# A change to a kernel

A Trainium2 kernel in raw Bass. Each change is traced through the code before it is run; then its result is given, and at the end why.

## The inputs

From the reference program:

~~~python
kernel_name = 'mk_adj_ffn_d2_adj_r2_2b304d'
~~~

The reference program's inputs, by name, type and shape:

~~~text
x: float32 [8192, 128]
adj: int32 [8192, 8192]
L0_gnn_W: float32 [128, 128]
L0_gnn_a: float32 [256, 1]
L0_ffn_W_gat: float32 [128, 16]
L0_ffn_att_src: float32 [4, 4]
L0_ffn_att_dst: float32 [4, 4]
L0_ffn_b_gat: float32 [16]
L0_ffn_ln_gamma: float32 [16]
L0_ffn_ln_beta: float32 [16]
L0_ffn_W1: float32 [4, 128, 256]
L0_ffn_b1: float32 [4, 256]
L0_ffn_W2: float32 [4, 256, 128]
L0_ffn_b2: float32 [4, 128]
L0_ffn_edge_index: int32 [2, 524288]
L1_gnn_W1: float32 [128, 128]
L1_gnn_b1: float32 [128]
L1_gnn_W2: float32 [128, 128]
L1_gnn_Ww: float32 [1, 128]
L1_gnn_bw: float32 [1]
L1_ffn_router_w: float32 [8, 128]
L1_ffn_w1: float32 [8, 341, 128]
L1_ffn_w2: float32 [8, 128, 341]
L1_ffn_w3: float32 [8, 341, 128]
~~~

## The kernel

This version passes the check below. Parts that the changes do not touch are left out, as marked.

~~~python
import math
from contextlib import ExitStack
import concourse.bass as bass
from concourse import mybir
ALU = mybir.AluOpType
ACT = mybir.ActivationFunctionType
AX = mybir.AxisListType
F32 = mybir.dt.float32
BF16 = mybir.dt.bfloat16
I32 = mybir.dt.int32
U16 = mybir.dt.uint16
U8 = mybir.dt.uint8
# ... lines 13 to 26 left out
class Chain:
    def __init__(self, eng, sem):
        self.eng, self.sem, self.n = eng, sem, 0
    def __call__(self, ins):
        self.n += 1
        ins.then_inc(self.sem, 1)
        self.eng.wait_ge(self.sem, self.n)
class Phase:
# ... lines 35 to 48 left out
    def sem(self, name):
        sem = self.nc.alloc_semaphore(f"{self.tag}_{name}")
        self.taken.append(sem.num)
        return sem
    def sems(self, *names):
        return [self.sem(n) for n in names]
# ... lines 55 to 78 left out
def project_edges(nc, ident, x, X, W_gat, att_src, att_dst, XT, tab, tab_out, rows):
# ... lines 80 to 86 left out
    with Phase(nc, "pj1") as ph:
# ... lines 88 to 97 left out
        x_in = [ph.sem(f"x_in{q}") for q in range(Q)]
# ... lines 99 to 189 left out
def sort_and_project(nc, ident, edge_index, N, rec, plan, ctl, repeat,
# ... lines 191 to 206 left out
    with Phase(nc, "sort") as ph:
# ... lines 208 to 214 left out
        with Phase(nc, "pack") as pk:
# ... lines 216 to 269 left out
            raw_in = [pk.sem(f"raw_in{k}") for k in range(NR)]
            pk_out = [pk.sem(f"pk_out{k}") for k in range(2)]
# ... lines 272 to 283 left out
            x_in = [pk.sem(f"x_in{k}") for k in range(4)]
            h_out = [pk.sem(f"h_out{k}") for k in range(2)]
# ... lines 286 to 591 left out
        with Phase(nc, "bucket") as pb:
# ... lines 593 to 616 left out
            raw_in = [pb.sem(f"raw_in{k}") for k in range(NRB)]
            pk_out = [pb.sem(f"pk_out{k}") for k in range(2)]
# ... lines 619 to 626 left out
            with nc.Block() as block:
# ... lines 628 to 660 left out
                def _(sp):
# ... lines 662 to 667 left out
                    with sp.Fori(0, fills) as i:
                        sp.dma_start(slots[:, bass.ds(i * (FILL * NF), FILL * NF), :], empty[:]).then_inc(fill_out, 16)
                    groups = sp.value_load(ctl[0:1, 2:3], min_val=1, max_val=CE // GB)
                    with sp.Fori(0, groups) as i:
                        sp.wait_ge(placed, i + 1)
                        sp.sem_inc(passed, 1)
                        sp.dma_start(plan[:, bass.ds(i * GB, GB), :], recs[:, bass.ds(i * GB, GB), :]).then_inc(plan_out, 16)
# ... lines 675 to 682 left out
                def _(dve):
# ... lines 684 to 689 left out
                    def hots(out, i):
                        return nc.vector.tensor_tensor(out, tile_no[:], partB[:, bass.ds(i * GB, GB)].unsqueeze(1).to_broadcast([P, NF, GB]), ALU.is_equal)
# ... lines 692 to 711 left out
                    with dve.Fori(0, groups) as i:
                        step = LoopSteps(dve, dve_step, first + 8 + i * EDGE)
                        cols = bass.ds(i * GB, GB)
# ... lines 715 to 731 left out
                    with dve.Fori(0, same_groups) as i:
                        for b in range(2):
                            dve.wait_ge(same_counted, 2 * i + b + 1)
                            cols = bass.ds(i * GC + b * HC, GC)
# ... lines 736 to 759 left out
                    pack(range(FIRST))
                    pe.wait_ge(held_ok, 1)
                    nc.tensor.matmul(BASE[:, 0, 0:NF], tri[:], held[:], start=True, stop=True)
                    nc.tensor.matmul(BASE[:, 1, 0:NF], ones[:], held[:], start=True, stop=True).then_inc(base_ok, 1)
                    pack(range(FIRST, UNITS))
                    with pe.Fori(0, same_groups) as i:
                        for b in range(2):
                            pe.wait_ge(same_hot, 2 * i + b + 1)
                            for c in range(GC):
                                ins = nc.tensor.matmul(HISTC[:, 0:NF], OPC[b][:, :, c], OFC[b][:, :, c], start=False, stop=False, skip_group_check=True)
                            ins.then_inc(same_counted, 1)
                    nc.tensor.matmul(HISTC[:, 0:NF], zero[:], zero[:, 0:NF], start=False, stop=True, skip_group_check=True).then_inc(same_ok, 1)
def scatter_records(nc, pool, ph, rec, plan, ctl):
    HC = 8
    GROUP = 2 * HC
    LAST = rec.shape[0] - 1
    ahead = ph.sbuf("ahead", [P, GROUP, 3], I32)
    part = [ph.sbuf(f"part{h}", [P, HC, 3], I32) for h in range(2)]
    ahead_in, copied, passed = ph.sem("ahead_in"), ph.sem("part_copied"), ph.sem("scat_passed")
    scat = [ph.sem(f"scat{h}") for h in range(2)]
    groups = pool.value_load(ctl[0:1, 0:1], min_val=2, max_val=(plan.shape[1] - GROUP) // GROUP)
    pool.dma_start(ahead[:], plan[:, 0:GROUP, :]).then_inc(ahead_in, 16)
    def group(i):
        pool.wait_ge(ahead_in, i * 16 + 16)
        pool.sem_inc(passed, 1)
        for h in range(2):
            if not isinstance(i, int):
                pool.wait_ge(scat[h], i * (16 * HC))
                pool.sem_inc(passed, 1)
            nc.gpsimd.tensor_copy(part[h][:], ahead[:, h * HC:(h + 1) * HC, :]).then_inc(copied, 1)
            pool.wait_ge(copied, 2 * i + h + 1)
            pool.sem_inc(passed, 1)
            if h:
                pool.dma_start(ahead[:], plan[:, bass.ds((i + 1) * GROUP, GROUP), :]).then_inc(ahead_in, 16)
            for c in range(HC):
                pool.indirect_dma_start(rec, bass.IndirectOffsetOnAxis(ap=part[h][:, c, 2:3], axis=0),
                                        part[h][:, c, 0:2], None, bounds_check=LAST, oob_is_err=False).then_inc(scat[h], 16)
    group(0)
    with pool.Fori(1, groups) as i:
        group(i)
    scattered = pool.snap(groups * (16 * HC))
    loaded = pool.snap(groups * 16 + 16)
    for h in range(2):
        pool.wait_ge(scat[h], scattered)
        pool.sem_inc(passed, 1)
    pool.wait_ge(ahead_in, loaded)
    pool.sem_inc(passed, 1)
def one_hots_across(nc, off_hot, part_hot, value, off, part, NF, GC):
    return (nc.vector.tensor_tensor(off_hot[:], value[:, 0:NF, :], off.unsqueeze(1).to_broadcast([P, NF, GC]), ALU.is_equal),
            nc.vector.tensor_tensor(part_hot[:], value[:], part.unsqueeze(1).to_broadcast([P, P, GC]), ALU.is_equal))
def top_two(nc, step, score, left, sel, best, free):
    NE = score.shape[2]
    T = score.shape[1]
    src = score
    for k in range(2):
        step(nc.vector.tensor_reduce(best[:, k, :], src, AX.X, ALU.max))
        step(nc.vector.tensor_tensor(sel[k], src, best[:, k, :].unsqueeze(2).to_broadcast([P, T, NE]), ALU.is_equal))
        step(nc.vector.memset(free, 1.0))
        for e in range(NE):
            step(nc.vector.tensor_tensor(sel[k][:, :, e], sel[k][:, :, e], free, ALU.mult))
            if e < NE - 1:
                step(nc.vector.tensor_tensor(free, free, sel[k][:, :, e], ALU.subtract))
        if k == 0:
            step(nc.vector.scalar_tensor_tensor(out=left, in0=sel[0], scalar=-LOW, in1=score, op0=ALU.mult, op1=ALU.add))
            src = left
def edge_gates(nc, ident, rec, tab, tab_out, rows, ctl, repeat, b_gat, ln_gamma, ln_beta, G, XT, W1, b1, W2, b2, y, YB, y_in):
    N, TW = tab.shape
    NE = G.shape[2]
    HE = b_gat.shape[0]
    NH = HE // NE
    T = N // P
    VW = NH + HE
    CK = 16
    RG = T // CK
    MOST = rec.shape[0] // (P * T)
    rv = rec.rearrange("(p c) k -> p c k", p=P)
    D, HID = W1.shape[1], W1.shape[2]
    K = HID // P
    NG = N // BANK
    GQ = BANK // P
# ... lines 840 to 845 stand in the diff
        near = ph.sbuf("near", [P, T, 3 * NH], BF16)
        ext = ph.sbuf("ext", [P, 2 * NH])
        levels = ph.sbuf("levels", [1, 1], I32)
        offs = ph.sbuf("offs", [1, 1], I32)
        shift = ph.sbuf("shift", [P, 1])
        agg = ph.sbuf("agg", [P, T, HE])
        todo = ph.sbuf("todo", [P, T, NH])
        lastrow = ph.sbuf("lastrow", [P, TW])
        par = ph.sbuf("par", [P, 3, HE])
        RC = [ph.sbuf(f"RC{k}", [P, CK, 2], I32) for k in range(RG)]
        rc_in = [ph.sem(f"rc_in{k}") for k in range(RG)]
        with Phase(nc, "pre") as pp:
            rest = pp.sbuf("rest", [P, T, NH])
            col = pp.sbuf("col", [2 * NH, 1])
            diag = pp.sbuf("diag", [2 * NH, 2 * NH])
            one8 = pp.sbuf("one8", [2 * NH, P])
            lev = pp.sbuf("lev", [1, NH + 1])
            PS = pp.psum("ps", [P, 2, BANK])
            dve_step, ext_ok, turned, diag_ok, all_ok = pp.sems("dve_step", "ext_ok", "turned", "diag_ok", "all_ok")
            with nc.Block() as block:
                @block.sync
                def _(sp):
                    sp.dma_start(RC[0][:], rv[:, 0:CK, :]).then_inc(rc_in[0], 16)
                @block.vector
                def _(dve):
                    step = Chain(dve, dve_step)
                    step(nc.vector.tensor_reduce(ext[:, 0:NH], a_src.rearrange("p t h -> p h t"), AX.X, ALU.max))
                    step(nc.vector.tensor_reduce(ext[:, NH:2 * NH], a_src.rearrange("p t h -> p h t"), AX.X, ALU.min))
                    step(nc.vector.tensor_scalar(ext[:, NH:2 * NH], ext[:, NH:2 * NH], -1.0, None, ALU.mult))
                    step(nc.vector.memset(one8[:], 1.0))
                    dve.sem_inc(ext_ok, 1)
                    step(nc.vector.tensor_copy(near[:, :, 0:NH], a_dst))
                    step(nc.vector.tensor_tensor(rest[:], a_dst, near[:, :, 0:NH], ALU.subtract))
                    step(nc.vector.tensor_copy(near[:, :, NH:2 * NH], rest[:]))
                    dve.wait_ge(turned, 1)
                    step(nc.vector.tensor_reduce(col[:], PS[0:2 * NH, 0, 0:P], AX.X, ALU.max))
                    step(nc.vector.tensor_scalar(diag[:], ident[0:2 * NH, 0:2 * NH], col[:], None, ALU.mult))
                    dve.sem_inc(diag_ok, 1)
                    step(nc.vector.tensor_tensor(rest[:], rest[:], near[:, :, NH:2 * NH], ALU.subtract))
                    step(nc.vector.tensor_copy(near[:, :, 2 * NH:3 * NH], rest[:]))
                    step(nc.vector.memset(agg[:], 0.0))
                    step(nc.vector.memset(todo[:], 1.0))
                    step(nc.vector.memset(shift[:], LEVEL))
                    step(nc.vector.memset(offs[:], 0))
                    dve.wait_ge(all_ok, 1)
                    step(nc.vector.tensor_copy(ext[:], PS[:, 1, 0:2 * NH]))
                    step(nc.vector.tensor_tensor(lev[:, 0:NH], ext[0:1, 0:NH], ext[0:1, NH:2 * NH], ALU.add))
                    step(nc.vector.tensor_reduce(lev[:, NH:NH + 1], lev[:, 0:NH], AX.X, ALU.max))
                    step(nc.vector.tensor_scalar(lev[:, NH:NH + 1], lev[:, NH:NH + 1], 1.0, 1.0 / LEVEL, ALU.add, ALU.mult))
                    step(nc.vector.tensor_scalar(lev[:, NH:NH + 1], lev[:, NH:NH + 1], 1.0, float(MOST_LEVELS), ALU.add, ALU.min))
                    step(nc.vector.tensor_copy(levels[:], lev[:, NH:NH + 1]))
                @block.tensor
                def _(pe):
                    pe.wait_ge(ext_ok, 1)
                    nc.tensor.transpose(PS[0:2 * NH, 0, 0:P], ext[:], ident[:]).then_inc(turned, 1)
                    pe.wait_ge(diag_ok, 1)
                    nc.tensor.matmul(PS[:, 1, 0:2 * NH], one8[:], diag[:], start=True, stop=True).then_inc(all_ok, 1)
        with Phase(nc, "edges") as pr:
            GT = [pr.sbuf(f"GT{k}", [P, CK, TW]) for k in range(RG)]
            node_no = pr.sbuf("node_no", [P, P])
            identB = pr.sbuf("identB", [P, P], BF16)
            OH = [pr.sbuf(f"OH{k}", [P, CK, P], BF16) for k in range(RG)]
            OHT = pr.sbuf("OHT", [P, CK, P], BF16)
            VP = pr.sbuf("VP", [P, CK, 3, VW], BF16)
            df = pr.sbuf("df", [P, CK])
            adv = pr.sbuf("adv", [P, CK, NH])
            lim = pr.sbuf("lim", [P, CK, NH])
            most = pr.sbuf("most", [P, CK, NH])
            lg = pr.sbuf("lg", [P, CK, NH])
            z = pr.sbuf("z", [P, CK, NH])
            val = pr.sbuf("val", [P, CK, VW])
            rem = pr.sbuf("rem", [P, CK, VW])
            red = [pr.sbuf(f"red{k}", [P, HK, VW]) for k in range(2)]
            acc = pr.sbuf("acc", [P, T, VW])
            nz = pr.sbuf("nz", [P, T, 2, NH])
            ny = pr.sbuf("ny", [P, 2, T, NH])
            den = pr.sbuf("den", [P, T, NH])
            good = pr.sbuf("good", [P, T, NH])
            A = YB[2][:].rearrange("p e (c w) -> p (e c w)", c=4).rearrange("p (k t e) -> p k t e", k=2, t=T)
            b2f = YB[3][:, 0, :].rearrange("p (e d) -> p e d", e=NE)
            b2lo = YB[3][:, 1:3, :].rearrange("p k (e d) -> p k e d", e=NE)
            up = pr.sbuf("up", [P, NE, HID])
            down = pr.sbuf("down", [P, NE, K, D])
            b1col = pr.sbuf("b1col", [P, NE, K])
            b2part = pr.sbuf("b2part", [P, NE, D], BF16)
            b2s = pr.sbuf("b2s", [P, NE, GQ, D], BF16)
            oneB = pr.sbuf("oneB", [P, P], BF16)
            HH = [[YB[0][:, b * K + k, :] for k in range(K)] for b in range(2)]
            YS = [YB[1][:, e, :] for e in range(NE)]
            HP = pr.psum("hp", [P, K, BANK])
            YP = pr.psum("yp", [P, BANK])
            TB = [pr.psum(f"tb{h}", [P, HK * P], BF16) for h in range(2)]
            LK = pr.psum("lk", [P, BANK])
            OUT = [pr.psum(f"out{h}", [P, BANK]) for h in range(2)]
            level_ok, oh_ok, turned, oht_ok, lk_ok, lk_read, z_ok, w_ok, gt_read, vp_ok, sc_ok, acc_ok = pr.sems(
                "level_ok", "oh_ok", "turned", "oht_ok", "lk_ok", "lk_read", "z_ok", "w_ok", "gt_read", "vp_ok", "sc_ok", "acc_ok")
            dve_step, node_ok, node_exp, passed, counted, last_in, id_ok = pr.sems(
                "dve_step", "node_ok", "node_exp", "passed", "counted", "last_in", "id_ok")
# ... lines 944 to 950 stand in the diff
                return eng.value_load(ctl[0:1, 1:2], min_val=LEAD + 1, max_val=MOST)
            def levels_of(eng):
                return eng.value_load(levels[0:1, 0:1], min_val=1, max_val=MOST_LEVELS)
            def begin(eng, l):
                eng.wait_ge(level_ok, l + 1)
                eng.sem_inc(passed, 1)
                return eng.value_load(offs[0:1, 0:1], min_val=0, max_val=far)
            with nc.Block() as block:
                @block.sync
                def _(sp):
                    def load(first, g, k):
                        sp.wait_ge(gt_read, k + 1)
                        sp.sem_inc(passed, 1)
                        sp.dma_start(RC[g][:], rv[:, first, :]).then_inc(rc_in[g], 16)
                    sp.wait_ge(b2_clear, 1)
                    for r in range(NB2):
                        sp.dma_start(b2f[32 * r:32 * r + 1, :, :], b2.rearrange("(o e) d -> o e d", o=1)).then_inc(b2_in, 16)
                    sp.dma_start(up[:], W1.rearrange("e c h -> c e h")).then_inc(w_in, 16)
                    for k in range(K):
                        sp.dma_start(down[:, :, k, :], W2[:, k * P:(k + 1) * P, :].rearrange("e h c -> h e c")).then_inc(w_in, 16)
                    for e in range(NE):
                        for k in range(K):
                            sp.dma_start(b1col[:, e, k:k + 1], b1[e, k * P:(k + 1) * P].rearrange("(h o) -> h o", o=1)).then_inc(w_in, 16)
                    sp.wait_ge(tab_out, 16)
                    sp.dma_start(lastrow[:], tab[N - 1:N, :].to_broadcast([P, TW])).then_inc(last_in, 16)
                    for k, v in enumerate((b_gat, ln_gamma, ln_beta)):
                        sp.dma_start(par[:, k, :], v.rearrange("(o c) -> o c", o=1).to_broadcast([P, HE])).then_inc(last_in, 16)
                    before = sp.value_load(ctl[0:1, 5:6], min_val=LEAD, max_val=MOST - 1)
                    n = levels_of(sp)
                    with sp.Fori(0, n) as l:
                        off = begin(sp, l)
                        with sp.Fori(0, before) as r:
                            for g in range(RG):
                                load(bass.ds(r * T + (g + 1) * CK, CK), (g + 1) % RG, (off + r) * RG + g + 1)
                        end = off + before
                        for g in range(RG - 1):
                            load(bass.ds(before * T + (g + 1) * CK, CK), g + 1, end * RG + g + 1)
                        load(slice(0, CK), 0, end * RG + RG)
                    total = begin(sp, n)
                    sp.wait_ge(rc_in[0], total * 16 + 16)
                    sp.sem_inc(passed, 1)
                @block.gpsimd
                def _(pool):
                    nc.gpsimd.iota(node_no[:], pattern=[[1, P]], base=0, channel_multiplier=0,
                                   allow_small_or_imprecise_dtypes=True).then_inc(counted, 1)
                    pool.wait_ge(tab_out, 16)
                    rounds = rounds_of(pool)
                    n = levels_of(pool)
                    with pool.Fori(0, n) as l:
                        off = begin(pool, l)
                        with pool.Fori(0, rounds) as r:
                            for g in range(RG):
                                pool.wait_ge(gt_read, (off + r) * RG + g + 1)
                                pool.sem_inc(passed, 1)
# ... lines 1005 to 1012 stand in the diff
                    step = LoopSteps(dve, dve_step)
                    now = step.now
                    nc.vector.memset(b2f, 0.0).then_inc(b2_clear, 1)
                    nc.vector.tensor_copy(identB[:], ident[:]).then_inc(id_ok, 1)
                    now(nc.vector.memset(acc[:], 0.0))
                    dve.sem_inc(gt_read, RG)
                    dve.sem_inc(lk_read, 1)
                    dve.sem_inc(acc_ok, 1)
                    dve.sem_inc(level_ok, 1)
                    def one_hots(g):
                        now(nc.vector.tensor_copy(df[:], RC[g][:, :, 0]))
                        now(nc.vector.tensor_tensor(OH[g][:], node_no[:].unsqueeze(1).to_broadcast([P, CK, P]),
                                                    df[:].unsqueeze(2).to_broadcast([P, CK, P]), ALU.is_equal))
                        dve.sem_inc(oh_ok, 1)
                    def gather_sums(g, seen):
                        dve.wait_ge(sc_ok, seen)
                        dve.sem_inc(passed, 1)
                        for h in range(2):
                            o = g * CK + h * HK
                            now(nc.vector.tensor_reduce(red[h][:], OUT[h][:, 0:HK * 3 * VW].rearrange("p (c k v) -> p c v k", c=HK, k=3), AX.X, ALU.add))
                            now(nc.vector.tensor_tensor(acc[:, o:o + HK, :], acc[:, o:o + HK, :], red[h][:], ALU.add))
                        dve.sem_inc(acc_ok, 1)
                    dve.wait_ge(counted, 1)
                    dve.wait_ge(rc_in[0], 16)
                    one_hots(0)
                    dve.wait_ge(b2_in, 16 * NB2)
                    now(nc.vector.tensor_copy(b2part[:], b2f))
                    now(nc.vector.tensor_tensor(b2lo[:, 0], b2f, b2part[:], ALU.subtract))
                    step(nc.vector.tensor_copy(b2part[32:64], b2lo[32:64, 0]))
                    now(nc.vector.tensor_copy(b2part[64:P], b2lo[64:P, 0]))
                    now(nc.vector.tensor_tensor(b2lo[64:P, 1], b2lo[64:P, 0], b2part[64:P], ALU.subtract))
                    now(nc.vector.tensor_copy(b2part[64:P], b2lo[64:P, 1]))
                    now(nc.vector.tensor_copy(b2s[:], b2part[:].unsqueeze(2).to_broadcast([P, NE, GQ, D])))
                    now(nc.vector.memset(oneB[:], 1.0))
                    dve.sem_inc(b2_ok, 1)
                    assert step.n == START, step.n
                    def heads(x):
                        return x.rearrange("p c (h e) -> p c h e", h=NH)
                    def over(x):
                        return x.unsqueeze(3).to_broadcast([P, x.shape[1], NH, NE])
                    def among(x, n):
                        return x.unsqueeze(1).to_broadcast([P, n, x.shape[1]])
                    n = levels_of(dve)
                    with dve.Fori(0, n) as l:
                        off = begin(dve, l)
                        step = LoopSteps(dve, dve_step, START + off * (RG * IN_CHUNK) + l * (AHEAD + AT_END))
                        now = step.now
                        dve.wait_ge(last_in, 64)
                        now(nc.vector.tensor_tensor(nz[:, :, 0, :], a_src, a_dst, ALU.add))
                        now(nc.vector.tensor_tensor(nz[:, :, 1, :], a_dst, among(lastrow[:, HE:HE + NH], T), ALU.add))
                        now(nc.vector.tensor_tensor(ny[:, 0], a_dst, among(ext[:, 0:NH], T), ALU.add))
                        now(nc.vector.scalar_tensor_tensor(out=ny[:, 1], in0=ny[:, 0], scalar=0.2, in1=ny[:, 0], op0=ALU.mult, op1=ALU.max))
                        now(nc.vector.scalar_tensor_tensor(out=nz[:], in0=nz[:], scalar=0.2, in1=nz[:], op0=ALU.mult, op1=ALU.max))
                        now(nc.vector.tensor_scalar(ny[:, 1], ny[:, 1], shift[:], None, ALU.subtract))
                        now(nc.vector.tensor_tensor(nz[:], nz[:], ny[:, 1].unsqueeze(2).to_broadcast([P, T, 2, NH]), ALU.subtract))
                        now(nc.vector.tensor_scalar(nz[:], nz[:], LEVEL, None, ALU.min))
                        dve.sem_inc(node_ok, 1)
                        dve.wait_ge(node_exp, l + 1)
                        dve.sem_inc(passed, 1)
                        own, twin = nz[:, :, 0, :], nz[:, :, 1, :]
                        now(nc.vector.tensor_tensor(twin, twin, repeat[:].unsqueeze(2).to_broadcast([P, T, NH]), ALU.mult))
                        now(nc.vector.tensor_tensor(den[:], own, twin, ALU.add))
                        now(nc.vector.tensor_tensor(heads(A[:, 0]), heads(rows[:, :, 0:HE]), over(own), ALU.mult))
                        now(nc.vector.tensor_tensor(heads(A[:, 1]), over(twin), heads(among(lastrow[:, 0:HE], T)), ALU.mult))
                        now(nc.vector.tensor_tensor(A[:, 0], A[:, 0], A[:, 1], ALU.add))
                        assert step.n == AHEAD, step.n
                        dve.sem_inc(passed, 1)
                        with dve.Fori(0, rounds) as r:
                            step = LoopSteps(dve, dve_step, START + AHEAD + (off + r) * (RG * IN_CHUNK) + l * (AHEAD + AT_END))
                            now = step.now
                            for g in range(RG):
                                k = (off + r) * RG + g
                                dve.wait_ge(lk_ok, k + 2)
                                dve.sem_inc(passed, 1)
                                now(nc.vector.tensor_reduce(adv[:], LK[:, 0:CK * 3 * NH].rearrange("p (c k h) -> p c h k", c=CK, k=3), AX.X, ALU.add))
                                dve.sem_inc(lk_read, 1)
# ... lines 1089 to 1096 stand in the diff
                                now(nc.vector.tensor_scalar(z[:], z[:], LEVEL, None, ALU.min))
                                dve.sem_inc(z_ok, 1)
                                dve.wait_ge(rc_in[(g + 1) % RG], (off + r) * 16 + (16 if g + 1 < RG else 32))
                                dve.sem_inc(passed, 1)
                                one_hots((g + 1) % RG)
                                dve.wait_ge(w_ok, k + 1)
                                dve.sem_inc(passed, 1)
                                now(nc.vector.tensor_tensor(heads(val[:, :, NH:VW]), heads(GT[g][:, :, 0:HE]), over(val[:, :, 0:NH]), ALU.mult))
                                dve.sem_inc(gt_read, 1)
                                now(nc.vector.tensor_copy(VP[:, :, 0, :], val[:]))
                                now(nc.vector.tensor_tensor(rem[:], val[:], VP[:, :, 0, :], ALU.subtract))
                                now(nc.vector.tensor_copy(VP[:, :, 1, :], rem[:]))
                                now(nc.vector.tensor_tensor(rem[:], rem[:], VP[:, :, 1, :], ALU.subtract))
                                now(nc.vector.tensor_copy(VP[:, :, 2, :], rem[:]))
                                dve.sem_inc(vp_ok, 1)
                                gather_sums(g, k + 1)
                            assert step.n == RG * IN_CHUNK, step.n
                        end = off + rounds
                        step = LoopSteps(dve, dve_step, START + AHEAD + end * (RG * IN_CHUNK) + l * (AHEAD + AT_END))
                        now = step.now
                        now(nc.vector.tensor_tensor(den[:], den[:], acc[:, :, 0:NH], ALU.add))
                        now(nc.vector.scalar_tensor_tensor(out=good[:], in0=den[:], scalar=0.5, in1=todo[:], op0=ALU.is_gt, op1=ALU.mult))
                        now(nc.vector.tensor_tensor(todo[:], todo[:], good[:], ALU.subtract))
                        now(nc.vector.tensor_scalar(den[:], den[:], 1e-16, None, ALU.add))
                        now(nc.vector.reciprocal(den[:], den[:]))
                        now(nc.vector.tensor_tensor(den[:], den[:], good[:], ALU.mult))
                        now(nc.vector.tensor_tensor(A[:, 0], A[:, 0], acc[:, :, NH:VW], ALU.add))
                        now(nc.vector.tensor_tensor(heads(A[:, 0]), heads(A[:, 0]), over(den[:]), ALU.mult))
                        now(nc.vector.tensor_tensor(agg[:], agg[:], A[:, 0], ALU.add))
                        now(nc.vector.tensor_scalar(shift[:], shift[:], LEVEL, None, ALU.add))
                        dve.sem_inc(passed, 1)
                        now(nc.vector.tensor_tensor(offs[:], offs[:], ctl[0:1, 1:2], ALU.add))
                        now(nc.vector.memset(acc[:], 0.0))
                        dve.sem_inc(level_ok, 1)
                        assert step.n == AT_END, step.n
                @block.scalar
                def _(act):
                    rounds = rounds_of(act)
                    for e in range(NE):
                        act.sem_inc(y_out[e], 16)
                    act.sem_inc(hid_ok, K)
                    act.sem_inc(y_used, 1)
                    act.sem_inc(oht_ok, 2)
                    def turned_hots(k):
                        act.wait_ge(lk_ok, k + 1)
                        act.sem_inc(passed, 1)
                        for h in range(2):
                            act.wait_ge(turned, k * 2 + h + 1)
                            act.sem_inc(passed, 1)
                            nc.scalar.copy(OHT[:, h * HK:(h + 1) * HK, :].rearrange("p c e -> p (c e)"), TB[h][:]).then_inc(oht_ok, 1)
                    def weights_of(k):
                        act.wait_ge(z_ok, k + 1)
                        act.sem_inc(passed, 1)
                        nc.scalar.activation(val[:, :, 0:NH], z[:], ACT.Exp).then_inc(w_ok, 1)
                    def hidden(u, e):
                        for k in range(K):
                            act.wait_ge(h_ok, u * K + k + 1)
                            act.sem_inc(passed, 1)
                            nc.scalar.activation(HH[e % 2][k], HP[:, k, :], ACT.Gelu, bias=b1col[:, e, k:k + 1]).then_inc(hid_ok, 1)
                    def leave(l, q, u, e):
                        act.wait_ge(y_ok, u + 1)
                        act.sem_inc(passed, 1)
                        act.wait_ge(y_out[e], (l * NG + q) * 16 + 16)
                        act.sem_inc(passed, 1)
                        nc.scalar.copy(YS[e], YP[:]).then_inc(y_used, 1)
                        act.wait_ge(y_used, u + 2)
                        act.sem_inc(passed, 1)
                        act.dma_start(y[q * NE + e + 1], YS[e]).then_inc(y_out[e], 16)
                    act.wait_ge(w_in, 16 * (1 + K + NE * K))
                    n = levels_of(act)
                    with act.Fori(0, n) as l:
                        off = begin(act, l)
                        act.wait_ge(node_ok, l + 1)
                        act.sem_inc(passed, 1)
                        nc.scalar.activation(nz[:], nz[:], ACT.Exp).then_inc(node_exp, 1)
                        with act.Fori(0, LEAD) as r:
                            for g in range(RG):
                                k, q = (off + r) * RG + g, r * RG + g
                                u = (l * NG + q) * NE
                                hidden(u, 0)
# ... lines 1177 to 1183 left out
                        with act.Fori(LEAD, rounds) as r:
                            for g in range(RG):
                                k = (off + r) * RG + g
# ... lines 1187 to 1193 left out
                def _(pe):
                    def hidden(u, e):
                        for k in range(K):
                            pe.wait_ge(hid_ok, u * K + k + 1)
                            pe.sem_inc(passed, 1)
                            nc.tensor.matmul(HP[:, k, :], up[:, e, k * P:(k + 1) * P], XT[:, bass.ds(slab[0] * GQ, GQ), :],
# ... lines 1200 to 1211 left out
                    def look_up(k, g):
# ... lines 1213 to 1222 left out
                        for h in range(2):
                            pe.wait_ge(oht_ok, k * 2 + h + 3)
                            pe.sem_inc(passed, 1)
                            for c in range(h * HK, (h + 1) * HK):
                                ins = nc.tensor.matmul(LK[:, c * 3 * NH:(c + 1) * 3 * NH], OHT[:, c, :], near[:, g * CK + c, :], start=True, stop=True)
                        ins.then_inc(lk_ok, 1)
                    def scatter(k, g):
# ... lines 1230 to 1233 left out
                        for c in range(CK):
# ... lines 1235 to 1244 left out
                    with pe.Fori(0, n) as l:
                        off = begin(pe, l)
                        with pe.Fori(0, LEAD) as r:
                            for g in range(RG):
                                k, q = (off + r) * RG + g, r * RG + g
# ... lines 1250 to 1259 left out
                        with pe.Fori(LEAD, rounds) as r:
                            for g in range(RG):
                                k = (off + r) * RG + g
# ... lines 1263 to 1306 left out
class LoopSteps:
    def __init__(self, eng, sem, base=0):
        self.eng, self.sem, self.base, self.n = eng, sem, base, 0
    def __call__(self, ins):
        self.n += 1
        ins.then_inc(self.sem, 1)
        return self.base + self.n
    def now(self, ins):
        self.eng.wait_ge(self.sem, self(ins))
def attend_leaky(nc, adj, adjT, H, WD, srow, scol, dcol, low, levels, prop, ident, packed_adj, weights, beside):
# ... lines 1317 to 1341 left out
    with Phase(nc, "at0") as ph:
# ... lines 1343 to 1365 left out
        start_ok, sum_ok, sum_out, mean_ok, mean_out, dve_step, passed = ph.sems(
            "start_ok", "sum_ok", "sum_out", "mean_ok", "mean_out", "dve_step", "passed")
# ... lines 1368 to 1371 left out
        in_b = [ph.sem(f"in{b}") for b in range(NR)]
        stored = [ph.sem(f"stored{b}") for b in range(2)]
# ... lines 1374 to 1388 left out
        with nc.Block() as block:
# ... lines 1390 to 1393 left out
            def _(sp):
                def row(i):
                    return srow[bass.ds(i * R, R), :].rearrange("(o c) k -> o (c k)", o=1).to_broadcast([P, R])
# ... lines 1397 to 1472 left out
            def _(dve):
# ... lines 1474 to 1524 left out
                def body(l, i, q, e):
                    step = LoopSteps(dve, dve_step, START + AT_LEVEL + l * (AT_LEVEL + (NB + 1) * IN_BODY) + i * IN_BODY)
                    for v in range(V):
# ... lines 1528 to 1537 left out
                        if v == PROJECT + 3:
                            finish(step, e, bass.ds(i * RT, RT))
# ... lines 1540 to 1614 left out
def attend_route(nc, ident, adjT, X, F, row_w, dcol, low, levels, router_w, slots, tiles):
# ... lines 1616 to 1630 left out
    with Phase(nc, "at1") as ph:
# ... lines 1632 to 1673 left out
        used, fin, dve_step, ev_ok, exp_ok, left_ok, part_ok, split_ok, passed = ph.sems(
            "used", "fin", "dve_step", "ev_ok", "exp_ok", "left_ok", "part_ok", "split_ok", "passed")
        var_ok, sqrt_ok, y_ok, y2_ok, turned, t_out, l_ok, ex_ok, soft_ok, both_ok, rank_ok, routed = ph.sems(
            "var_ok", "sqrt_ok", "y_ok", "y2_ok", "turned", "t_out", "l_ok", "ex_ok", "soft_ok", "both_ok", "rank_ok", "routed")
        table_step = ph.sem("table_step")
        dest_ok, sent, all_sent, rw_in, r_ok, r_out, made, pool_step, count_ok, zeroed = ph.sems(
            "dest_ok", "sent", "all_sent", "rw_in", "r_ok", "r_out", "made", "pool_step", "count_ok", "zeroed")
        in_b = [ph.sem(f"in{b}") for b in range(NBUF)]
        scat = [ph.sem(f"scat{g}") for g in range(GB)]
# ... lines 1683 to 1693 left out
        with nc.Block() as block:
            @block.sync
            def _(sp):
# ... lines 1697 to 1709 left out
                for e in range(NE):
                    n = sp.value_load(cnti[0:1, 0, e:e + 1], min_val=0, max_val=N)
                    sp.dma_start(slots[bass.ds(n + e * REGION, BANK), :].rearrange("(p q) c -> p q c", q=4), zero[:]).then_inc(zeroed, 16)
                sp.wait_ge(zeroed, 16 * (NE + 1))
            @block.gpsimd
            def _(pool):
# ... lines 1716 to 1731 left out
                def body(l, i, q):
                    for g in range(GB):
# ... lines 1734 to 1737 left out
                        for k in range(2):
                            for x in range(QT):
                                pool.indirect_dma_start(slots, bass.IndirectOffsetOnAxis(ap=dest[g][:, k, x:x + 1], axis=0),
# ... lines 1741 to 1828 left out
            def _(dve):
# ... lines 1830 to 1865 left out
                def finish(step, i, q, g, x):
                    t = bass.ds((GB * i + g) * QT + x, 1)
# ... lines 1868 to 1886 left out
                def route(step, i, q, g):
# ... lines 1888 to 1890 left out
                    def line(x):
                        return X[:, bass.ds((GB * i + g) * QT + x, 1), :].rearrange("p a d -> p (a d)")
# ... lines 1893 to 1911 left out
                    own = ids[:, bass.ds((GB * i + g) * QT, QT)]
# ... lines 1913 to 1986 left out
def experts(nc, tag, X, XT, G, hidden, up, down, gate=None, b1=None, b2=None, gates=None, out=None):
# ... lines 1988 to 1995 left out
    with Phase(nc, tag) as ph:
# ... lines 1997 to 2005 left out
        gates_in = ph.sem("gates_in")
        n_in = 0 if gate is not None else NE * K + 1
        with nc.Block() as block:
# ... lines 2009 to 2022 left out
            def _(pe):
                def hidden_part(g, e, k):
# ... lines 2025 to 2028 left out
                    for s, w in enumerate([up] if gate is None else [up, gate]):
                        ins = nc.tensor.matmul(HP[0:n, u % 2, s, :], w[:, e, o:o + n], XT[:, bass.ds(g * GT, GT), :], start=True, stop=True)
# ... lines 2031 to 2071 left out
            def _(dve):
# ... lines 2073 to 2077 left out
                def add(g, e, gx, ex):
# ... lines 2079 to 2081 left out
                    for q in range(GT):
                        t = bass.ds(gx * GT + q, 1)
# ... lines 2084 to 2101 left out
def experts_routed(nc, ident, X, F, hidden, weights, slots, tiles, y, out):
# ... lines 2103 to 2115 left out
    with Phase(nc, "ex1") as ph:
# ... lines 2117 to 2123 left out
        to = [ph.sbuf(f"to{b}", [P, GT], I32) for b in range(B)]
# ... lines 2125 to 2128 left out
        turned, xs_ok, h_ok, silu_ok, hid_ok, y_ok, ys_ok, meta_ok, passed, x_out = ph.sems(
            "turned", "xs_ok", "h_ok", "silu_ok", "hid_ok", "y_ok", "ys_ok", "meta_ok", "passed", "x_out")
        sl_in = [ph.sem(f"sl_in{b}") for b in range(B)]
        wb_in = [ph.sem(f"wb_in{b}") for b in range(B)]
        y_out = [ph.sem(f"y_out{b}") for b in range(B)]
        z_in = [ph.sem(f"z_in{q}") for q in range(NQ)]
        added, sent = ph.sems("added", "sent")
        with nc.Block() as block:
            @block.sync
            def _(sp):
                def load(j, b):
                    r = sp.value_load(tiles[0:1, 1, j], min_val=0, max_val=MOST)
                    sp.dma_start(SL[b][:], slots[bass.ds(r, BANK), :].rearrange("(p q) c -> p q c", q=GT)).then_inc(sl_in[b], 16)
                def fetch(j, b):
                    e = sp.value_load(tiles[0:1, 0, j], min_val=0, max_val=NE - 1)
                    sp.dma_start(WB[b][:], weights[bass.ds(e, 1), :, :].rearrange("a p w -> p (a w)")).then_inc(wb_in[b], 16)
# ... lines 2145 to 2147 left out
                with sp.Fori(0, NI) as i:
                    for b in range(B):
# ... lines 2150 to 2153 left out
                        load(bass.ds((i + 1) * B + b, 1), b)
                        sp.wait_ge(y_ok, i * B + b + 1)
                        sp.sem_inc(passed, 1)
                        fetch(bass.ds((i + 1) * B + b, 1), b)
# ... lines 2158 to 2273 left out
            def _(pool):
                pool.sem_inc(sent, B)
                with pool.Fori(0, NI) as i:
                    for b in range(B):
                        pool.wait_ge(ys_ok, i * B + b + 2)
                        pool.sem_inc(passed, 1)
                        for q in range(GT):
                            pool.indirect_dma_start(y, bass.IndirectOffsetOnAxis(ap=to[b][:, q:q + 1], axis=0),
# ... lines 2282 to 2284 left out
def combine_project(nc, ident, X, F, G, y, YB, y_in, w1, w2, w3, wts, row_w, dcol, low, levels, W1, b1, W2, Ww, bw):
# ... lines 2286 to 2298 left out
    with Phase(nc, "cmb") as ph:
# ... lines 2300 to 2321 left out
        raw_in = [ph.sem(f"raw_in{b}") for b in range(2)]
        w_out = [ph.sem(f"w_out{b}") for b in range(2)]
# ... lines 2324 to 2510 left out
def graph_network(nc, x, adj, L0_gnn_W, L0_gnn_a, L0_ffn_W_gat, L0_ffn_att_src, L0_ffn_att_dst, L0_ffn_b_gat,
# ... lines 2512 to 2534 left out
    with Phase(nc, "top") as top:
# ... lines 2536 to 2557 left out
        with Phase(nc, "f0") as ph:
# ... lines 2559 to 2561 left out
            tab_out = ph.sem("tab_out")
            project_edges(nc, ident, x, X, L0_ffn_W_gat, L0_ffn_att_src, L0_ffn_att_dst, XT, tab, tab_out, rows)
            YB = [ph.sbuf(f"YB{j}", [P, NE0, BANK]) for j in range(8)]
            y_in = [ph.sem(f"y_in{j}") for j in range(8)]
# ... lines 2566 to 2587 left out
~~~

## The check

Each version is built for the chip and then run in the instruction-level simulator with its race detector on. The run must end, and the outputs must be finite and agree with the reference within bounds. A version can fail by a data race, a semaphore race, a deadlock, NaN or inf, wrong values, a read of memory that it has not written, or a refusal by the build. The simulator fills memory that was never written with NaN and refuses most reads of bytes that still belong to an earlier tile.

## Change 1, to the kernel above

~~~diff
--- before.py
+++ after.py
@@ -840,6 +840,7 @@
     NB2 = 3
     LEAD = NG // RG
     HK = CK // 2
+    FLIGHT = 2
     a_src, a_dst = rows[:, :, HE:HE + NH], rows[:, :, HE + NH:TW]
     assert HID == K * P and K == 2 and NE == 4 and RG == 4 and LEAD == 4
     with Phase(nc, "gat") as ph:
@@ -944,7 +945,7 @@
             w_in, b2_clear, b2_in, b2_ok, h_ok, hid_ok, y_ok, y_used = pr.sems(
                 "w_in", "b2_clear", "b2_in", "b2_ok", "h_ok", "hid_ok", "y_ok", "y_used")
             y_out = [pr.sem(f"y_out{e}") for e in range(NE)]
-            gt_in = [pr.sem(f"gt_in{k}") for k in range(RG)]
+            gt_in = [[pr.sem(f"gt_in{k}_{f}") for f in range(FLIGHT)] for k in range(RG)]
             START, IN_CHUNK, AHEAD, AT_END = 11, 20, 13, 12
             far = 1 << 21
             def rounds_of(eng):
@@ -1005,8 +1006,11 @@
                                 pool.wait_ge(rc_in[g], (off + r) * 16 + 16)
                                 pool.sem_inc(passed, 1)
                                 for c in range(CK):
+                                    if c >= FLIGHT:
+                                        pool.wait_ge(gt_in[g][c % FLIGHT], (off + r) * (16 * CK // FLIGHT) + 16 * (c // FLIGHT))
+                                        pool.sem_inc(passed, 1)
                                     pool.indirect_dma_start(GT[g][:, c, :], None, tab,
-                                                            bass.IndirectOffsetOnAxis(ap=RC[g][:, c, 1:2], axis=0)).then_inc(gt_in[g], 16)
+                                                            bass.IndirectOffsetOnAxis(ap=RC[g][:, c, 1:2], axis=0)).then_inc(gt_in[g][c % FLIGHT], 16)
                 @block.vector
                 def _(dve):
                     rounds = rounds_of(dve)
@@ -1089,8 +1093,9 @@
                                 now(nc.vector.tensor_tensor(lim[:], adv[:], among(ext[:, 0:NH], CK), ALU.add))
                                 now(nc.vector.scalar_tensor_tensor(out=most[:], in0=lim[:], scalar=0.2, in1=lim[:], op0=ALU.mult, op1=ALU.max))
                                 now(nc.vector.tensor_scalar(most[:], most[:], shift[:], None, ALU.subtract))
-                                dve.wait_ge(gt_in[g], (off + r) * (16 * CK) + 16 * CK)
-                                dve.sem_inc(passed, 1)
+                                for f in range(FLIGHT):
+                                    dve.wait_ge(gt_in[g][f], (off + r) * (16 * CK // FLIGHT) + 16 * CK // FLIGHT)
+                                    dve.sem_inc(passed, 1)
                                 now(nc.vector.tensor_tensor(lg[:], GT[g][:, :, HE:HE + NH], adv[:], ALU.add))
                                 now(nc.vector.scalar_tensor_tensor(out=z[:], in0=lg[:], scalar=0.2, in1=lg[:], op0=ALU.mult, op1=ALU.max))
                                 now(nc.vector.tensor_tensor(z[:], z[:], most[:], ALU.subtract))
~~~

### Trace

1. Hunks in the diff's order.
 - `FLIGHT = 2` is a new Python constant in `edge_gates`.
 - `gt_in` changes from four semaphores to a 4 x 2 list named `gt_in{k}_{f}`, all from Phase "edges".
 - The gpsimd gather loop gains, for c >= 2, a wait on `gt_in[g][c % 2]` and a `passed` increment. The gather's own increment moves to `gt_in[g][c % FLIGHT]`. It touches GT[g], RC[g] and tab.
 - The vector engine's single wait on `gt_in[g]` becomes two waits, one per f, each followed by a `passed` increment. No tile, shape, PSUM bank or access pattern changes.

2. Geometry. `CK = 16` and `HK = 8`. The assert fixes RG = 4 and LEAD = 4. `16 * CK // FLIGHT` evaluates left to right as 256 // 2 = 128. One chunk of group g issues 16 gathers, c = 0..15. Even c goes to semaphore [g][0] and odd c to [g][1], so each gets 8 gathers of 16, which is 128. The base for the next round, (off + r) * 128, grows by exactly that amount.

3. Pool, first trip (off = 0, r = 0, g = 0).
 - `pool.wait_ge(gt_read, 1)` passes on the vector engine's `dve.sem_inc(gt_read, RG)`, and `rc_in[0]` needs 16.
 - c = 0 and c = 1 issue unguarded, one on each semaphore.
 - c = 2 waits [0][0] >= 0 + 16*1 = 16, which c = 0 alone supplies.
 - c = 3 waits [0][1] >= 16, supplied by c = 1.
 - c = 4 waits 32, supplied by c = 0 and c = 2.
 - c = 14 waits 16*7 = 112 on [0][0], where c = 0, 2, ..., 12 are seven gathers and give 112. c = 15 waits 112 on [0][1], likewise.
 After issue the totals reach 128 and 128. Every target equals the sum of all earlier gathers on that semaphore, so none asks for a count that is still to be issued. The wait cannot block forever.

4. Can a wait be met by the wrong increments? The Trainium skill's DMA page warns that two DMAs in flight on one semaphore can fill each other's count, because each engine posts its own +1. Here, when c = 4 waits for 32, c = 2 was issued only after the 16 of c = 0 was complete. At most one gather is therefore outstanding per semaphore, and 32 means both have landed in full. The target is always the current maximum possible count, so no partial mixture reaches it early.

5. Does that hold across rounds, where c = 0 and c = 1 have no guard on `gt_in`? Take r = 1, g = 0. The pool waits `gt_read` >= (0+1)*4 + 0 + 1 = 5. The initial 4 plus one increment is needed, and that increment follows the multiply reading GT[0] for k = 0. Before that multiply the vector engine waited for [0][0] and [0][1] >= 128. Both semaphores are then at 128 with nothing outstanding. c = 2 of this round waits 128 + 16 = 144, met only by the new c = 0. In a middle trip, off + r = 7 and g = 2, the pool waits gt_read >= 31, meaning 27 chunks consumed, k = 0..26. Chunk k = 26 is r = 6, g = 2, the previous use of GT[2]. The base is 7*128 = 896, which agrees.

6. Level change. `off` comes from `offs`, which the vector engine raises by the round count before `level_ok`. With rounds = R, the first trip of level 1 has base R*128, which is what R rounds deposited. `gt_read` there needs R*4 + g + 1, again the consumption of the group's last chunk. At the last trip the vector engine waits (total-1)*128 + 128 on both lanes, so no gather is outstanding at phase end.

7. Vector engine. For round r it waits `gt_in[g][0]` and `gt_in[g][1]` >= (off + r)*128 + 128. Lane 0 covers even columns of GT[g] and lane 1 covers odd columns, and the loop visits both before `GT[g][:, :, HE:HE + NH]` is read. Lane 0 alone would leave column c = 15 unordered, but `for f in range(FLIGHT)` closes that. The later read of `GT[g][:, :, 0:HE]` follows on the same queue behind those waits. `dve_step` receives no new increment, because only `passed` does, so IN_CHUNK = 20 and the asserts still hold.

8. New cycle? Pool now waits for its own gathers before issuing others. A gather needs RC[g], already awaited through `rc_in[g]`, and tab, awaited through `tab_out`. Neither depends on later pool work. The vector engine waits for chunk k while pool may be at most four chunks ahead, and pool's `gt_in` wait is on work already issued. Sync's reload of RC[g] hangs on `gt_read`, which comes after all gathers of that chunk have landed, so the index bytes stay stable. No cycle forms.

9. Extra `passed` increments: 14 per chunk on gpsimd and one more per chunk on the vector engine. No printed line waits on this phase's `passed`, so no threshold shifts. Each `gt_in` lane now peaks at half its former value. The Trainium skill does not say what the largest semaphore value is, so the growth of `passed` remains a small doubt.

10. Semaphore space. Edges allocates 12 + 7 + 8 + 4 + 4 = 35 before and 39 after. Live with it in the printed lines are `rc_in` (4), `y_in` (8) and `tab_out` (1). The Trainium skill gives 256 per core, so four more should fit. Names are unique, and `taken` receives each one because the inner call is still `pr.sem`.

11. Remaining uses of `gt_in`. A leftover scalar use would now pass a list and break the build. The printed sync, gpsimd, vector and scalar lines show none outside the diff. Parts of the scalar and tensor bodies are left out and cannot be checked. The chain from GT to the tensor engine runs through `vp_ok`, not `gt_in`. The new waits use register expressions of the same form as the former vector wait, 56 more per pool round body; the scalar body already holds many of the same kind.

12. Weighing. The counts close for first, middle, last and level-crossing trips. The riskiest new access is the unguarded c = 0 and c = 1 gather of the next round into GT[g], on a semaphore reused by count. It is closed by `pool.wait_ge(gt_read, (off + r) * RG + g + 1)` behind the vector engine's two lane waits. The residue is register or counter pressure in unseen builder behaviour. The forecast is that the version passes.

Verdict before the run: it passes the check (chance of passing: 91 in 100).

### Result

The version passed the check. It also gave the right result on a Trainium2 chip.

## Why change 1 passed

A near version failed with a semaphore race:

~~~text
SemaphoreRace: Pool (I-8037) waits for semaphore $144 edges_gt_in0 >= 16, which can be met by Pool (I-8028) (incremented it to 16) and also by Pool (I-8031) (incremented it to 32): on hardware the wait may pass after either.
~~~

From that version to this one:

~~~diff
--- before.py
+++ after.py
@@ -946,5 +946,5 @@
                 "w_in", "b2_clear", "b2_in", "b2_ok", "h_ok", "hid_ok", "y_ok", "y_used")
             y_out = [pr.sem(f"y_out{e}") for e in range(NE)]
-            gt_in = [pr.sem(f"gt_in{k}") for k in range(RG)]
+            gt_in = [[pr.sem(f"gt_in{k}_{f}") for f in range(FLIGHT)] for k in range(RG)]
             START, IN_CHUNK, AHEAD, AT_END = 11, 20, 13, 12
             far = 1 << 21
@@ -1008,8 +1008,8 @@
                                 for c in range(CK):
                                     if c >= FLIGHT:
-                                        pool.wait_ge(gt_in[g], (off + r) * (16 * CK) + 16 * (c - FLIGHT + 1))
+                                        pool.wait_ge(gt_in[g][c % FLIGHT], (off + r) * (16 * CK // FLIGHT) + 16 * (c // FLIGHT))
                                         pool.sem_inc(passed, 1)
                                     pool.indirect_dma_start(GT[g][:, c, :], None, tab,
-                                                            bass.IndirectOffsetOnAxis(ap=RC[g][:, c, 1:2], axis=0)).then_inc(gt_in[g], 16)
+                                                            bass.IndirectOffsetOnAxis(ap=RC[g][:, c, 1:2], axis=0)).then_inc(gt_in[g][c % FLIGHT], 16)
                 @block.vector
                 def _(dve):
@@ -1094,6 +1094,7 @@
                                 now(nc.vector.scalar_tensor_tensor(out=most[:], in0=lim[:], scalar=0.2, in1=lim[:], op0=ALU.mult, op1=ALU.max))
                                 now(nc.vector.tensor_scalar(most[:], most[:], shift[:], None, ALU.subtract))
-                                dve.wait_ge(gt_in[g], (off + r) * (16 * CK) + 16 * CK)
-                                dve.sem_inc(passed, 1)
+                                for f in range(FLIGHT):
+                                    dve.wait_ge(gt_in[g][f], (off + r) * (16 * CK // FLIGHT) + 16 * CK // FLIGHT)
+                                    dve.sem_inc(passed, 1)
                                 now(nc.vector.tensor_tensor(lg[:], GT[g][:, :, HE:HE + NH], adv[:], ALU.add))
                                 now(nc.vector.scalar_tensor_tensor(out=z[:], in0=lg[:], scalar=0.2, in1=lg[:], op0=ALU.mult, op1=ALU.max))
~~~

The easiest place to break was the wait that lets Pool issue gather c while an earlier gather is still in flight. It holds because each lane has its own semaphore: `gt_in[g][c % FLIGHT]`, with target `(off + r) * (16 * CK // FLIGHT) + 16 * (c // FLIGHT)`. That target is the sum of every gather already issued on the lane, so at most one is outstanding there and no other increment can meet the wait.

The near version kept one `gt_in[g]` and waited for `16 * (c - FLIGHT + 1)`. At c = 2 the target is 16 with two gathers in flight, 32 in all. The message names this shape: a wait for `edges_gt_in0 >= 16`, "which can be met by" I-8028 and also by I-8031. That these are the gathers c = 0 and c = 1 is likely. The DMA page gives the same rule: engines finish independently, so two DMAs sharing a semaphore can fill each other's count, and each in-flight slot needs its own.

Across rounds, `pool.wait_ge(gt_read, (off + r) * RG + g + 1)` keeps c = 0 and c = 1 behind the vector engine's waits on both lanes.

The trace in hindsight. The forecast was right. Step 4 decided it: one gather outstanding per lane, each target the lane's full issued count. Steps 5 and 7 close the round boundary and the two-lane read; the recounts (112 at c = 14 and 15, 128 per round, 896 at off + r = 7, 39 semaphores, 14 and 1 extra `passed` increments) agree. Step 11's "56 more per pool round body" also agrees, as 14 per chunk over four chunks, and the new waits do have the form of the former vector wait, since `16 * CK // FLIGHT` is a Python constant. Steps 9, 10 and 11 left doubts about counter growth, semaphore space and unseen uses of `gt_in`; the passing build and run settle them for this case.

To carry over. When a change bounds DMAs in flight by waiting on their completion semaphore, check that each wait's target equals all increments issued on that semaphore so far; a lower target with several DMAs outstanding needs one semaphore per in-flight slot, unless the increments it leaves out are ordered after those it counts.
